# A change to a kernel

A Trainium2 kernel in raw Bass. Each change is traced through the code before it is run; then its result is given, and at the end why.

## The inputs

From the reference program:

~~~python
kernel_name = 'mk_dlrm_tower_d1_rec_r8_0f9653'
~~~

The reference program's inputs, by name, type and shape:

~~~text
dense_ctx: float32 [2048, 16]
ids: int32 [2048, 39]
tbl_0: float32 [125000, 16]
tbl_1: float32 [12500, 16]
tbl_2: float32 [1000, 16]
tbl_3: float32 [12500, 16]
tbl_4: float32 [12500, 16]
tbl_5: float32 [125000, 16]
tbl_6: float32 [125000, 16]
tbl_7: float32 [1250, 16]
tbl_8: float32 [1000, 16]
tbl_9: float32 [125000, 16]
tbl_10: float32 [1250, 16]
tbl_11: float32 [12500, 16]
tbl_12: float32 [12500, 16]
tbl_13: float32 [125000, 16]
tbl_14: float32 [1000, 16]
tbl_15: float32 [12500, 16]
tbl_16: float32 [1000, 16]
tbl_17: float32 [125000, 16]
tbl_18: float32 [1250, 16]
tbl_19: float32 [12500, 16]
tbl_20: float32 [1250, 16]
tbl_21: float32 [12500, 16]
tbl_22: float32 [1000, 16]
tbl_23: float32 [1250, 16]
tbl_24: float32 [1000, 16]
tbl_25: float32 [12500, 16]
tbl_26: float32 [125000, 16]
tbl_27: float32 [1250, 16]
tbl_28: float32 [1000, 16]
tbl_29: float32 [12500, 16]
tbl_30: float32 [125000, 16]
tbl_31: float32 [125000, 16]
tbl_32: float32 [1000, 16]
tbl_33: float32 [1250, 16]
tbl_34: float32 [1250, 16]
tbl_35: float32 [12500, 16]
tbl_36: float32 [1000, 16]
tbl_37: float32 [12500, 16]
tbl_38: float32 [125000, 16]
W_top1: float32 [272, 512]
b_top1: float32 [512]
W_top2: float32 [512, 256]
b_top2: float32 [256]
W_top3: float32 [256, 1]
L0_rec_W1: float32 [128, 39, 39]
L0_rec_b1: float32 [128]
L0_rec_W2: float32 [128, 128, 39]
L0_rec_b2: float32 [128]
~~~

## The kernel

This version passes the check below. Lines that stand in the diff are not repeated here, as marked.

~~~python
from contextlib import ExitStack
import concourse.bass as bass
from concourse import mybir
F32 = mybir.dt.float32
F32R = mybir.dt.float32r
I32 = mybir.dt.int32
ALU = mybir.AluOpType
ACT = mybir.ActivationFunctionType
AX = mybir.AxisListType
P = 128
M = 39
D = 16
S = 128
SHIFTS = (M + 1) // 2
PER = P // M
# ... lines 16 to 22 stand in the diff
RING = 5
SLOTS = QUAD * NB
ACT_BANKS = (0, 3, 5, 7)
BLOCKS = [min(BANK, M - BANK * n) for n in range(NB)]
ACT_BLOCKS = [BLOCKS[n] if n in ACT_BANKS else 0 for n in range(NB)]
DVE_BLOCKS = [0 if n in ACT_BANKS else BLOCKS[n] for n in range(NB)]
NA = sum(ACT_BLOCKS)
NF = sum(DVE_BLOCKS)
ACT_UPTO = [sum(ACT_BLOCKS[:n + 1]) for n in range(NB)]
DVE_UPTO = [sum(DVE_BLOCKS[:n + 1]) for n in range(NB)]
LEAVES = NA + 1
ADDS = 5
SETS = 4
LAG = 2
PAIR = 2 * D
QUADS = PAIR // QUAD
# ... lines 39 to 53 stand in the diff
        def sem(name):
            return ctx.enter_context(nc.semaphore(name))
        w2h = sb("w2h", [P, M * S], F32R)
        w2l = sb("w2l", [P, M * S], F32R)
        leaves = sb("leaves", [P, SETS, LEAVES, S])
        leaves_flat = leaves[:].rearrange("p a b c -> p (a b c)")
        w2f = leaves_flat[:, 0:M * S]
        w1c = sb("w1c", [P, KT, S])
        w1t = sb("w1t", [P, KT, S])
        ident = sb("ident", [P, P])
        b1c = sb("b1c", [P, 1])
# ... lines 65 to 72 stand in the diff
        x1h = sb("x1h", [P, 2, QUAD * P], F32R)
# ... lines 74 to 91 stand in the diff
        b_in = sem("b_in")
        mlp_in = sem("mlp_in")
# ... lines 94 to 106 stand in the diff
        x1_sum = sem("x1_sum")
        x1_set = sem("x1_set")
        high_set = sem("high_set")
        low_set = sem("low_set")
        z1q_set = sem("z1q_set")
        z1_set = sem("z1_set")
        bank_full = sem("bank_full")
        fma = sem("fma")
# ... lines 115 to 122 stand in the diff
        m_r1 = sem("m_r1")
        m_h2 = sem("m_h2")
# ... lines 125 to 133 stand in the diff
            if isinstance(v, int) and v <= 0:
                return
            eng.wait_ge(s, v)
        def iterations(eng, body):
            body(0, True, False)
# ... lines 139 to 148 stand in the diff
            sp.dma_start(w1t[0:KR, 1:KT, :], w1b[:, 1:KT, :]).then_inc(w1_in, 16)
            sp.dma_start(b1c[:, :], b1.rearrange("(p a) -> p a", a=1)).then_inc(b_in, 16)
            sp.dma_start(w2f, w2).then_inc(w2_in, 16)
            sp.dma_start(b2r[:, :], b2.rearrange("(a s) -> a s", a=1).broadcast_to([P, S])).then_inc(b_in, 16)
            sp.dma_start(wt1s[:, 0:2, :], wt1[0:2 * P, :].rearrange("(k p) n -> p k n", p=P)).then_inc(mlp_in, 16)
            sp.dma_start(wt1s[0:DN, 2, :], wt1[2 * P:2 * P + DN, :]).then_inc(mlp_in, 16)
            sp.dma_start(wt2s[:, :, :], wt2.rearrange("(k p) n -> p k n", p=P)).then_inc(mlp_in, 16)
# ... lines 156 to 171 stand in the diff
            pool.wait_ge(set_up, 1)
            pool.affine_select(out=ident[:, :], in_=ident[:, :], compare_op=ALU.not_equal, fill=1.0, base=0,
                               pattern=[[-1, P]], channel_multiplier=1).then_inc(set_up, 1)
            def gather(u, f0, f1):
                for f in range(f0, f1):
                    pool.indirect_dma_start(
                        out=emb[:, u, f * D:(f + 1) * D], out_offset=None, in_=tables[f],
                        in_offset=bass.IndirectOffsetOnAxis(ap=idx[:, u, f:f + 1], axis=0)).then_inc(gathered[u], 16)
            def body(it, first, last):
                for t in range(PAIR):
                    u, d = divmod(t, D)
                    ahead = 1 if d < EARLY else 2
                    blk = u + ahead
                    v = blk % 2
                    if not (last and blk > 1):
                        if d == EARLY:
                            wait(pool, idx_in[v], it, 16, 16 * (blk // 2 + 1))
                            wait(pool, x0_set, it, 2, blk - 1)
                    if d == D - 2:
                        wait(pool, z1q_set, it, QUADS, (u + 1) * 4)
                        wait(pool, z1_set, it, 2, u)
                        pool.tensor_tensor(z1q[:, u, 0:2, :], z1q[:, u, 0:2, :], z1q[:, u, 2:4, :], ALU.add).then_inc(z1h, 1)
                        wait(pool, z1h, it, 2, u + 1)
                        pool.tensor_tensor(z1q[:, u, 0, :], z1q[:, u, 0, :], z1q[:, u, 1, :], ALU.add).then_inc(z1_set, 1)
                    r = t % SETS
                    wait(pool, scaled, it, PAIR * NA, (t + 1) * NA)
                    wait(pool, fma, it, PAIR * NF, (t + 1) * NF)
                    steps = [(leaves[:, r, 0:8, :], leaves[:, r, 8:16, :]),
                             (leaves[:, r, 0:4, :], leaves[:, r, 4:8, :]),
                             (leaves[:, r, 0:2, :], leaves[:, r, 2:4, :]),
                             (leaves[:, r, 0, :], leaves[:, r, 1, :]),
                             (leaves[:, r, 0, :], leaves[:, r, 16, :])]
                    for k, (a, b) in enumerate(steps):
                        if k:
                            wait(pool, tree, it, PAIR * ADDS, t * ADDS + k)
                        pool.tensor_tensor(a, a, b, ALU.add).then_inc(tree, 1)
                    if not (last and blk > 1):
                        done = M - 15 if ahead == 2 else -15
                        gather(v, GATHERS[d] - done, GATHERS[d + 1] - done)
            pool.wait_ge(idx_in[0], 16)
            gather(0, 0, M)
            pool.wait_ge(idx_in[1], 16)
            gather(1, 0, 15)
            iterations(pool, body)
        @block.scalar
        def _(act):
            def arrange(it, u, blk):
                wait(act, gathered[u], it, 16 * M, 16 * M * (blk // 2 + 1))
# ... lines 220 to 241 stand in the diff
                act.activation(x1f[:, q % 2, :], ps[:, X1, :], ACT.Relu, bias=b1c[:, :]).then_inc(x1_set, 1)
# ... lines 243 to 260 stand in the diff
                            wait(act, bank_full, it, PAIRB, t * NB + n + 1)
                        for k in range(ACT_BLOCKS[n]):
                            a = (ACT_UPTO[n - 1] if n else 0) + k
                            m = n * BANK + k
                            slot = LEAVES - 1 if a == 0 else a - 1
                            act.activation(leaves[:, r, slot, :], ps[:, n % RING, k * S:(k + 1) * S], ACT.Copy,
                                           scale=x0[:, u, d, m:m + 1]).then_inc(scaled, 1)
                        s = (t % QUAD) * NB + n
# ... lines 269 to 320 stand in the diff
                wait(dve, bank_full, it, PAIRB, (q - 1) * SLOTS)
# ... lines 322 to 328 stand in the diff
                blk, d = divmod(t, D)
# ... lines 330 to 336 stand in the diff
                    dve.scalar_tensor_tensor(out=acc, in0=total, scalar=0.0, in1=acc, op0=ALU.max,
                                             op1=ALU.add).then_inc(x2_set, 1)
            def body(it, first, last):
                for t in range(PAIR):
                    u, d = divmod(t, D)
                    r = t % SETS
                    for n in range(NB):
                        if DVE_BLOCKS[n]:
                            wait(dve, bank_full, it, PAIRB, t * NB + n + 1)
                        for k in range(DVE_BLOCKS[n]):
                            f = (DVE_UPTO[n - 1] if n else 0) + k
                            m = n * BANK + k
                            own = leaves[:, r, LEAVES - 2 + f % 2, :]
                            start = own
                            if f == 0:
                                start = b2r[:, :]
                            elif f == 1:
                                wait(dve, scaled, it, PAIR * NA, t * NA + 1)
                            else:
                                wait(dve, fma, it, PAIR * NF, t * NF + f - 1)
                            dve.scalar_tensor_tensor(out=own, in0=ps[:, n % RING, k * S:(k + 1) * S],
                                                     scalar=x0[:, u, d, m:m + 1], in1=start,
                                                     op0=ALU.mult, op1=ALU.add).then_inc(fma, 1)
                        s = (t % QUAD) * NB + n
# ... lines 361 to 366 stand in the diff
                            multiply(it, q, (s - 5) // 3)
                        if s == 31:
                            split_x1(it, q)
# ... lines 370 to 431 stand in the diff
                            wait(pe, low_set, it, QUADS, q)
                            wait(pe, high_set, it, QUADS, q)
                        g = t * NB + n - RING
                        tt, nn = divmod(g, NB)
                        if nn in ACT_BANKS:
                            wait(pe, scaled, it, PAIR * NA, tt * NA + ACT_UPTO[nn])
                        else:
                            wait(pe, fma, it, PAIR * NF, tt * NF + DVE_UPTO[nn])
                        par, at = (t // QUAD) % 2, (t % QUAD) * P
                        hi, lo = x1h[:, par, at:at + P], x1l[:, par, at:at + P]
                        w = slice(n * BANK * S, (n * BANK + BLOCKS[n]) * S)
                        dst = ps[:, n % RING, 0:BLOCKS[n] * S]
                        pe.matmul(dst, hi, w2h[:, w], start=True, stop=False)
                        pe.matmul(dst, hi, w2l[:, w], start=False, stop=False)
# ... lines 446 to 496 stand in the diff
    from concourse.bass_utils import run_bass_kernel_spmd
    a = {k: np.asarray(v) for k, v in inputs.items()}
# ... lines 499 to 509 stand in the diff
    }
    arrays = {n: np.ascontiguousarray(x) for n, x in arrays.items()}
    nc = bacc.Bacc("TRN2", target_bir_lowering=False, num_devices=1)
# ... lines 513 to 519 stand in the diff
~~~

## The check

Each version is built for the chip and then run in the instruction-level simulator with its race detector on. The run must end, and the outputs must be finite and agree with the reference within bounds. A version can fail by a data race, a semaphore race, a deadlock, NaN or inf, wrong values, a read of memory that it has not written, or a refusal by the build. The simulator fills memory that was never written with NaN and refuses most reads of bytes that still belong to an earlier tile.

## Change 1, to the kernel above

~~~diff
--- before.py
+++ after.py
@@ -16,7 +16,10 @@
 KT = -(-SHIFTS // PER)
 KR = PER * M
 WIDE = M + SHIFTS - 1
-WINS = PER - 1 + SHIFTS
+LOW = 64
+TURNED = LOW + 1
+XR = LOW + WIDE
+USES = KT + 2
 QUAD = 4
 BANK = 4
 NB = -(-M // BANK)
@@ -39,15 +42,13 @@
 PAIRB = PAIR * NB
 EARLY = 9
 GATHERS = [(M - 15) * d // EARLY for d in range(EARLY + 1)] + [M - 15 + 15 * (d - EARLY) // (D - EARLY) for d in range(EARLY + 1, D + 1)]
-def cin_kernel(nc, tables, ids, dense_t, w1a, w1b, b1, w2, b2, wt1, bt1, wt2, bt2, wt3, out):
+def cin_kernel(nc, tables, ids, dense_t, sel, w1a, w1b, b1, w2, b2, wt1, bt1, wt2, bt2, wt3, out):
     B = ids.shape[0]
     NBLK = B // P
     ITERS = NBLK // 2
     DN = dense_t.shape[0]
     N1 = wt1.shape[1] // P
     N2 = wt2.shape[1] // P
-    CH = 512
-    NCH = B // CH
     with ExitStack() as ctx:
         def sb(name, shape, dt=F32):
             return ctx.enter_context(nc.sbuf_tensor(name, shape, dt))
@@ -65,8 +66,10 @@
         b2r = sb("b2r", [P, S])
         idx = sb("idx", [P, 2, M], I32)
         emb = sb("emb", [P, 2, M * D])
-        x0 = sb("x0", [P, 2, D, WIDE])
-        win = sb("win", [P, QUAD, WINS * M])
+        x0 = sb("x0", [P, 2, D, TURNED])
+        xs = sb("xs", [XR, QUAD * P], F32R)
+        sels = sb("sels", [XR, (KT + 1) * KR], F32R)
+        self_ = sb("self", [XR, (KT + 1) * KR])
         fac = sb("fac", [P, 2, QUAD * P])
         pair = sb("pair", [P, KT, QUAD * P])
         x1f = sb("x1f", [P, 2, QUAD * P])
@@ -74,18 +77,16 @@
         x1l = sb("x1l", [P, 2, QUAD * P], F32R)
         z1q = sb("z1q", [P, 2, QUAD, P])
         z2p = sb("z2p", [P, 2, S])
-        z1 = sb("z1", [P, NBLK, P])
-        z2 = sb("z2", [P, NBLK, S])
         wt1s = sb("wt1s", [P, 3, N1 * P])
         wt2s = sb("wt2s", [P, N1, N2 * P])
         wt3s = sb("wt3s", [P, N2])
         bt1s = sb("bt1s", [P, N1])
         bt2s = sb("bt2s", [P, N2])
-        dts = sb("dts", [DN, B])
-        yrow = pair[0:1, :, :].rearrange("p a b -> p (a b)")[:, 0:B]
-        z2t = leaves_flat[:, 0:2 * CH].rearrange("p (a c) -> p a c", a=2)
-        h1 = leaves_flat[:, 2 * CH:(2 + 2 * N1) * CH].rearrange("p (a m c) -> p a m c", a=2, m=N1)
-        h2 = leaves_flat[:, (2 + 2 * N1) * CH:(2 + 2 * N1 + 2 * N2) * CH].rearrange("p (a m c) -> p a m c", a=2, m=N2)
+        dts = sb("dts", [DN, 2, P])
+        z2t = sb("z2t", [S, P])
+        h1 = sb("h1", [P, N1, P])
+        h2 = sb("h2", [P, N2, P])
+        yrow = sb("yrow", [1, 2, P])
         ps = ctx.enter_context(nc.psum_tensor("ps", [P, 8, 512], F32))
         TR, X1 = RING, RING + 2
         w1_in = sem("w1_in")
@@ -94,13 +95,18 @@
         w2_in = sem("w2_in")
         set_up = sem("set_up")
         w1_zero = sem("w1_zero")
+        xs_zero = sem("xs_zero")
         w1_sum = sem("w1_sum")
         w2_high = sem("w2_high")
         w2_low = sem("w2_low")
         idx_in = [sem("idx_in0"), sem("idx_in1")]
         gathered = [sem("gathered0"), sem("gathered1")]
         x0_set = sem("x0_set")
-        win_set = sem("win_set")
+        sel_in = sem("sel_in")
+        sel_set = sem("sel_set")
+        dense_in = [sem("dense_in0"), sem("dense_in1")]
+        hi0_set = sem("hi0_set")
+        lo0_set = sem("lo0_set")
         turned = sem("turned")
         fac_set = sem("fac_set")
         pair_set = sem("pair_set")
@@ -115,8 +121,6 @@
         scaled = sem("scaled")
         tree = sem("tree")
         x2_set = sem("x2_set")
-        z1_out = [sem("z1_out0"), sem("z1_out1")]
-        z2_out = [sem("z2_out0"), sem("z2_out1")]
         m_turn = sem("m_turn")
         m_z2t = sem("m_z2t")
         m_h1 = sem("m_h1")
@@ -125,9 +129,9 @@
         m_r2 = sem("m_r2")
         m_y = sem("m_y")
         m_yc = sem("m_yc")
-        y_out = sem("y_out")
+        y_out = [sem("y_out0"), sem("y_out1")]
         z1h = sem("z1h")
-        MLP_LOADS = 7
+        MLP_LOADS = 6
         block = ctx.enter_context(nc.Block())
         def wait(eng, s, it, per, k):
             v = it * per + k
@@ -139,10 +143,14 @@
             with eng.Fori(1, ITERS - 1) as it:
                 body(it, False, False)
             body(ITERS - 1, False, True)
+        out_rows = out.rearrange("(k b) a -> k (b a)", b=P)
         @block.sync
         def _(sp):
             for u in range(2):
                 sp.dma_start(idx[:, u, :], ids[u * P:(u + 1) * P, :]).then_inc(idx_in[u], 16)
+            sp.dma_start(self_[:, :], sel).then_inc(sel_in, 16)
+            for u in range(2):
+                sp.dma_start(dts[:, u, :], dense_t[:, u * P:(u + 1) * P]).then_inc(dense_in[u], 16)
             sp.dma_start(w1c[0:KR, :, :], w1a).then_inc(w1_in, 16)
             sp.wait_ge(w1_zero, 1)
             sp.dma_start(w1t[M:KR, 0, :], w1b[M:KR, 0, :]).then_inc(w1_in, 16)
@@ -156,16 +164,23 @@
             sp.dma_start(wt3s[:, :], wt3).then_inc(mlp_in, 16)
             sp.dma_start(bt1s[:, :], bt1).then_inc(mlp_in, 16)
             sp.dma_start(bt2s[:, :], bt2).then_inc(mlp_in, 16)
-            sp.dma_start(dts[:, :], dense_t).then_inc(mlp_in, 16)
             def body(it, first, last):
                 for u in range(2):
+                    if not first or u == 1:
+                        blk = u - 1
+                        v = blk % 2
+                        wait(sp, m_yc, it, 2, blk + 1)
+                        sp.dma_start(out_rows[bass.ds(it * 2 + blk, 1), :], yrow[0:1, v, :]).then_inc(y_out[v], 16)
+                        if not (last and u == 1):
+                            sp.dma_start(dts[:, v, :], dense_t[:, bass.ds((it * 2 + blk + 2) * P, P)]).then_inc(dense_in[v], 16)
                     if not last:
                         wait(sp, gathered[u], it, 16 * M, 16 * M)
                         sp.dma_start(idx[:, u, :], ids[bass.ds((it * 2 + u + 2) * P, P), :]).then_inc(idx_in[u], 16)
             iterations(sp, body)
-            sp.wait_ge(m_yc, NCH)
-            sp.dma_start(out.rearrange("b a -> a b"), yrow[:, :]).then_inc(y_out, 16)
-            sp.wait_ge(y_out, 16)
+            sp.wait_ge(m_yc, NBLK)
+            sp.dma_start(out_rows[NBLK - 1:NBLK, :], yrow[0:1, 1, :]).then_inc(y_out[1], 16)
+            for u in range(2):
+                sp.wait_ge(y_out[u], 16 * ITERS)
         @block.gpsimd
         def _(pool):
             pool.memset(ident[:, :], 0.0).then_inc(set_up, 1)
@@ -220,22 +235,14 @@
                 wait(act, fma, it, PAIR * NF, (blk - 1) * D * NF)
                 src = emb[:, u, :].rearrange("p (f d) -> p d f", d=D)
                 act.copy(x0[:, u, :, 0:M], src)
-                act.copy(x0[:, u, :, M:WIDE], src[:, :, 0:WIDE - M]).then_inc(x0_set, 1)
-            def windows(it, q, i):
-                blk, quad = divmod(q, 4)
-                if i == 0:
-                    wait(act, x0_set, it, 2, blk + 1)
-                    wait(act, turned, it, QUADS * (KT + 1), q * (KT + 1))
-                x = x0[:, blk % 2, quad * QUAD + i, 0:1]
-                row = [list(e) for e in x.ap][0]
-                src = [bass.AP(tensor=x.tensor, offset=x.offset, ap=[row, [step, n], [1, M]])
-                       for step, n in ((0, PER - 1), (1, SHIFTS))]
-                act.copy(win[:, i, 0:(PER - 1) * M].rearrange("p (k i) -> p k i", i=M), src[0]).then_inc(win_set, 1)
-                act.copy(win[:, i, (PER - 1) * M:].rearrange("p (k i) -> p k i", i=M), src[1]).then_inc(win_set, 1)
+                act.copy(x0[:, u, :, M:TURNED], src[:, :, 0:TURNED - M]).then_inc(x0_set, 1)
+            def high_x0(it, q):
+                wait(act, turned, it, QUADS * USES, q * USES + 1)
+                act.copy(xs[0:WIDE, :], ps[0:WIDE, TR + q * USES % 2, :]).then_inc(hi0_set, 1)
             def factor(it, q):
-                wait(act, turned, it, QUADS * (KT + 1), q * (KT + 1) + 1)
+                wait(act, turned, it, QUADS * USES, q * USES + 2)
                 wait(act, pair_set, it, QUADS * KT, (q - 1) * KT)
-                act.copy(fac[0:KR, q % 2, :], ps[0:KR, TR, :]).then_inc(fac_set, 1)
+                act.copy(fac[0:KR, q % 2, :], ps[0:KR, TR + (q * USES + 1) % 2, :]).then_inc(fac_set, 1)
             def relu_x1(it, q):
                 wait(act, x1_sum, it, QUADS, q + 1)
                 wait(act, z1q_set, it, QUADS, q - 1)
@@ -243,18 +250,22 @@
                 wait(act, x1_set, it, QUADS, q + 1)
                 wait(act, bank_full, it, PAIRB, (q - 1) * SLOTS)
                 act.copy(x1h[:, q % 2, :], x1f[:, q % 2, :]).then_inc(high_set, 1)
-            def keep_sums(it, blk):
-                u = blk % 2
-                wait(act, z1_set, it, 2, blk + 1)
-                act.dma_start(z1[:, bass.ds(it * 2 + blk, 1), :], z1q[:, u, 0:1, :]).then_inc(z1_out[u], 16)
-                wait(act, x2_set, it, PAIR, (blk + 1) * D)
-                act.dma_start(z2[:, bass.ds(it * 2 + blk, 1), :], z2p[:, u:u + 1, :]).then_inc(z2_out[u], 16)
+            def relu_h1(it, blk):
+                wait(act, m_h1, it, 2, blk + 1)
+                for m in range(N1):
+                    act.activation(h1[:, m, :], ps[:, X1, m * P:(m + 1) * P], ACT.Relu, bias=bt1s[:, m:m + 1]).then_inc(m_r1, 1)
+            def relu_h2(it, blk):
+                wait(act, m_h2, it, 2, blk + 1)
+                for m in range(N2):
+                    act.activation(h2[:, m, :], ps[:, X1, m * P:(m + 1) * P], ACT.Relu, bias=bt2s[:, m:m + 1]).then_inc(m_r2, 1)
+            def copy_y(it, blk):
+                wait(act, m_y, it, 2, blk + 1)
+                wait(act, y_out[blk % 2], it, 16, 16 * (blk // 2))
+                act.copy(yrow[0:1, blk % 2, :], ps[0:1, X1, 0:P]).then_inc(m_yc, 1)
             def body(it, first, last):
                 for t in range(PAIR):
                     u, d = divmod(t, D)
                     r = t % SETS
-                    if d == 3 and not (first and u == 0):
-                        keep_sums(it, u - 1)
                     wait(act, x2_set, it, PAIR, t - SETS + 1)
                     for n in range(NB):
                         if ACT_BLOCKS[n]:
@@ -269,52 +280,52 @@
                         q = t // QUAD + 1
                         if d == EARLY and n == 5 and not (last and u == 1):
                             arrange(it, (u + 1) % 2, u + 1)
-                        if s in range(26, 38, 3) and not (last and q + 1 >= QUADS):
-                            windows(it, q + 1, (s - 26) // 3)
+                        if s == 34 and not (last and q + 1 >= QUADS):
+                            high_x0(it, q + 1)
+                        if not (first and u == 0):
+                            if (q % 4, s) == (2, 0):
+                                relu_h1(it, u - 1)
+                            if (q % 4, s) == (2, 4):
+                                relu_h2(it, u - 1)
+                            if (q % 4, s) == (2, 8):
+                                copy_y(it, u - 1)
                         if last and q == QUADS:
                             continue
                         if s == 2:
                             factor(it, q)
                         if s == 30:
                             relu_x1(it, q)
+            act.wait_ge(sel_in, 16)
+            act.copy(sels[:, :], self_[:, :]).then_inc(sel_set, 1)
             act.wait_ge(w2_in, 16)
             act.copy(w2h[:, :], w2f).then_inc(w2_high, 1)
+            act.wait_ge(b_in, 32)
+            act.wait_ge(xs_zero, 1)
             arrange(0, 0, 0)
-            act.wait_ge(b_in, 32)
-            for i in range(QUAD):
-                windows(0, 0, i)
+            high_x0(0, 0)
             factor(0, 0)
-            for i in range(QUAD):
-                windows(0, 1, i)
+            high_x0(0, 1)
             relu_x1(0, 0)
             act.wait_ge(w2_low, 1)
+            act.wait_ge(mlp_in, 16 * MLP_LOADS)
             iterations(act, body)
-            keep_sums(ITERS - 1, 1)
-            def relu_h2(n):
-                for m in range(N2):
-                    act.wait_ge(m_h2, n * N2 + m + 1)
-                    if n >= 2:
-                        act.wait_ge(m_y, n - 1)
-                    act.activation(h2[:, n % 2, m, :], ps[:, TR + m, :], ACT.Relu, bias=bt2s[:, m:m + 1]).then_inc(m_r2, 1)
-            for n in range(NCH):
-                for m in range(N1):
-                    act.wait_ge(m_h1, n * N1 + m + 1)
-                    if n >= 2:
-                        act.wait_ge(m_h2, (n - 1) * N2)
-                    act.activation(h1[:, n % 2, m, :], ps[:, m, :], ACT.Relu, bias=bt1s[:, m:m + 1]).then_inc(m_r1, 1)
-                if n:
-                    relu_h2(n - 1)
-            relu_h2(NCH - 1)
+            relu_h1(ITERS - 1, 1)
+            relu_h2(ITERS - 1, 1)
+            copy_y(ITERS - 1, 1)
         @block.vector
         def _(dve):
             def multiply(it, q, t):
                 rows = KR if t < KT - 1 else (SHIFTS - PER * (KT - 1)) * M
-                wait(dve, turned, it, QUADS * (KT + 1), q * (KT + 1) + t + 2)
+                wait(dve, turned, it, QUADS * USES, q * USES + t + 3)
                 if t == 0:
                     wait(dve, fac_set, it, QUADS, q + 1)
                     wait(dve, x1_sum, it, QUADS, q)
-                dve.tensor_tensor(pair[0:rows, t, :], ps[0:rows, TR + (t + 1) % 2, :], fac[0:rows, q % 2, :],
+                dve.tensor_tensor(pair[0:rows, t, :], ps[0:rows, TR + (q * USES + t + 2) % 2, :], fac[0:rows, q % 2, :],
                                   ALU.mult).then_inc(pair_set, 1)
+            def low_x0(it, q):
+                wait(dve, hi0_set, it, QUADS, q + 1)
+                dve.tensor_tensor(xs[LOW:XR, :], ps[0:WIDE, TR + q * USES % 2, :], xs[0:WIDE, :].bitcast(F32),
+                                  ALU.subtract).then_inc(lo0_set, 1)
             def split_x1(it, q):
                 blk, quad = divmod(q, 4)
                 wait(dve, high_set, it, QUADS, q + 1)
@@ -322,7 +333,7 @@
                 dve.tensor_tensor(x1l[:, q % 2, :], x1f[:, q % 2, :], x1h[:, q % 2, :].bitcast(F32),
                                   ALU.subtract).then_inc(low_set, 1)
                 if quad == 0:
-                    wait(dve, z1_out[blk % 2], it, 16, 16 * (blk // 2))
+                    wait(dve, m_h1, it, 2, blk - 1)
                 dve.tensor_reduce(z1q[:, blk % 2, quad, :], x1f[:, q % 2, :].rearrange("p (d b) -> p b d", d=QUAD),
                                   AX.X, ALU.add).then_inc(z1q_set, 1)
             def finish(it, t):
@@ -330,7 +341,7 @@
                 wait(dve, tree, it, PAIR * ADDS, (t + 1) * ADDS)
                 total, acc = leaves[:, t % SETS, 0, :], z2p[:, blk % 2, :]
                 if d == 0:
-                    wait(dve, z2_out[blk % 2], it, 16, 16 * (blk // 2))
+                    wait(dve, m_turn, it, 2, blk - 1)
                     dve.tensor_scalar(acc, total, 0.0, None, ALU.max).then_inc(x2_set, 1)
                 else:
                     wait(dve, x2_set, it, PAIR, t)
@@ -361,6 +372,10 @@
                         q = t // QUAD + 1
                         if n == 5 and not (first and t < LAG):
                             finish(it, t - LAG)
+                        if s == 35 and not (last and q + 1 >= QUADS):
+                            low_x0(it, q + 1)
+                        if (q % 4, s) == (1, 35) and not (first and u == 0):
+                            copy_z2t(it, u - 1)
                         if last and q == QUADS:
                             continue
                         if s in range(5, 5 + 3 * KT, 3):
@@ -370,62 +385,100 @@
                 if last:
                     for t in range(PAIR - LAG, PAIR):
                         finish(it, t)
+            def copy_z2t(it, blk):
+                wait(dve, m_turn, it, 2, blk + 1)
+                dve.tensor_copy(z2t[:, :], ps[:, X1, 0:P]).then_inc(m_z2t, 1)
             dve.memset(w1t[0:KR, 0, :], 0.0).then_inc(w1_zero, 1)
+            dve.memset(xs[:, :].bitcast(F32), 0.0).then_inc(xs_zero, 1)
             dve.wait_ge(w1_in, 48)
             dve.tensor_tensor(w1c[0:KR, :, :], w1c[0:KR, :, :], w1t[0:KR, :, :], ALU.add).then_inc(w1_sum, 1)
             dve.wait_ge(w2_high, 1)
             dve.tensor_tensor(w2l[:, :], w2f, w2h[:, :].bitcast(F32), ALU.subtract).then_inc(w2_low, 1)
             dve.wait_ge(b_in, 32)
+            low_x0(0, 0)
             for t in range(KT):
                 multiply(0, 0, t)
+            low_x0(0, 1)
             split_x1(0, 0)
             iterations(dve, body)
-            def copy_y(n):
-                dve.wait_ge(m_y, n + 1)
-                dve.tensor_copy(yrow[0:1, n * CH:(n + 1) * CH], ps[0:1, X1, :]).then_inc(m_yc, 1)
-            dve.wait_ge(z2_out[0], 16 * ITERS)
-            dve.wait_ge(z2_out[1], 16 * ITERS)
-            for n in range(NCH):
-                dve.wait_ge(m_turn, n + 1)
-                if n >= 2:
-                    dve.wait_ge(m_h1, (n - 1) * N1)
-                dve.tensor_copy(z2t[:, n % 2, :], ps[:, 4, :]).then_inc(m_z2t, 1)
-                if n:
-                    copy_y(n - 1)
-            copy_y(NCH - 1)
+            copy_z2t(ITERS - 1, 1)
         @block.tensor
         def _(pe):
-            def turn(it, q, g):
+            def turn(it, q):
+                blk, quad = divmod(q, 4)
+                wait(pe, x0_set, it, 2, blk + 1)
+                wait(pe, pair_set, it, QUADS * KT, q * KT - 1)
+                for i in range(QUAD):
+                    mm = pe.transpose(ps[0:TURNED, TR + q * USES % 2, i * P:(i + 1) * P], x0[:, blk % 2, quad * QUAD + i, :],
+                                      ident[:, :])
+                mm.then_inc(turned, 1)
+            def select(it, q, g):
+                rows = KR if g < KT else (SHIFTS - PER * (KT - 1)) * M
                 if g == 0:
-                    wait(pe, win_set, it, QUADS * QUAD * 2, (q + 1) * QUAD * 2)
-                if g < 2:
-                    wait(pe, pair_set, it, QUADS * KT, (q - 1) * KT + KT - 1 + g)
+                    wait(pe, lo0_set, it, QUADS, q + 1)
+                    wait(pe, pair_set, it, QUADS * KT, q * KT)
                 elif g == 2:
                     wait(pe, fac_set, it, QUADS, q + 1)
-                else:
+                elif g > 2:
                     wait(pe, pair_set, it, QUADS * KT, q * KT + g - 2)
-                first = 0 if g == 0 else PER * g - 1
-                n = min(PER, WINS - first)
-                for i in range(QUAD):
-                    mm = pe.transpose(ps[0:n * M, TR + g % 2, i * P:(i + 1) * P], win[:, i, first * M:(first + n) * M],
-                                      ident[:, :])
-                mm.then_inc(turned, 1)
+                pe.matmul(ps[0:rows, TR + (q * USES + 1 + g) % 2, :], sels[:, g * KR:g * KR + rows], xs[:, :], start=True,
+                          stop=True).then_inc(turned, 1)
             def contract(it, q, t):
                 rows = KR if t < KT - 1 else (SHIFTS - PER * (KT - 1)) * M
                 wait(pe, pair_set, it, QUADS * KT, q * KT + t + 1)
                 if t == 0:
                     wait(pe, x1_set, it, QUADS, q)
+                    if q % 4 == 2:
+                        wait(pe, m_yc, it, 2, q // 4)
                 mm = pe.matmul(ps[:, X1, :], w1c[0:rows, t, :], pair[0:rows, t, :], start=(t == 0), stop=(t == KT - 1))
                 if t == KT - 1:
                     mm.then_inc(x1_sum, 1)
+            def turn_z2(it, blk):
+                wait(pe, x2_set, it, PAIR, (blk + 1) * D)
+                wait(pe, x1_set, it, QUADS, blk * 4 + 6)
+                pe.transpose(ps[:, X1, 0:P], z2p[:, blk % 2, :], ident[:, :]).then_inc(m_turn, 1)
+            def layer1(it, blk):
+                u = blk % 2
+                wait(pe, m_z2t, it, 2, blk + 1)
+                wait(pe, z1_set, it, 2, blk + 1)
+                wait(pe, dense_in[u], it, 16, 16 * (blk // 2 + 1))
+                zin = [(wt1s[:, 0, :], z1q[:, u, 0, :]), (wt1s[:, 1, :], z2t[:, :]), (wt1s[0:DN, 2, :], dts[:, u, :])]
+                for m in range(N1):
+                    for k, (w, x) in enumerate(zin):
+                        mm = pe.matmul(ps[:, X1, m * P:(m + 1) * P], w[:, m * P:(m + 1) * P], x, start=(k == 0), stop=(k == 2))
+                mm.then_inc(m_h1, 1)
+            def layer2(it, blk):
+                wait(pe, m_r1, it, 2 * N1, (blk + 1) * N1)
+                for m in range(N2):
+                    for k in range(N1):
+                        mm = pe.matmul(ps[:, X1, m * P:(m + 1) * P], wt2s[:, k, m * P:(m + 1) * P], h1[:, k, :],
+                                       start=(k == 0), stop=(k == N1 - 1))
+                mm.then_inc(m_h2, 1)
+            def layer3(it, blk):
+                wait(pe, m_r2, it, 2 * N2, (blk + 1) * N2)
+                for k in range(N2):
+                    mm = pe.matmul(ps[0:1, X1, 0:P], wt3s[:, k:k + 1], h2[:, k, :], start=(k == 0), stop=(k == N2 - 1))
+                mm.then_inc(m_y, 1)
             def body(it, first, last):
                 for t in range(PAIR):
+                    u = t // D
                     for n in range(NB):
                         s = (t % QUAD) * NB + n
                         q = t // QUAD + 1
+                        if s == 32 and not (last and q + 1 >= QUADS):
+                            turn(it, q + 1)
+                        if not (first and u == 0):
+                            if (q % 4, s) == (1, 33):
+                                turn_z2(it, u - 1)
+                            if (q % 4, s) == (1, 38):
+                                layer1(it, u - 1)
+                            if (q % 4, s) == (2, 2):
+                                layer2(it, u - 1)
+                            if (q % 4, s) == (2, 6):
+                                layer3(it, u - 1)
                         if not (last and q == QUADS):
                             if s in range(1, 1 + 3 * (KT + 1), 3):
-                                turn(it, q, (s - 1) // 3)
+                                select(it, q, (s - 1) // 3)
                             if s in range(10, 10 + 3 * KT, 3):
                                 contract(it, q, (s - 10) // 3)
                         if s == 0:
@@ -446,51 +499,21 @@
                         pe.matmul(dst, lo, w2h[:, w], start=False, stop=True).then_inc(bank_full, 1)
             pe.wait_ge(set_up, 2)
             pe.wait_ge(w1_sum, 1)
+            pe.wait_ge(sel_set, 1)
+            turn(0, 0)
             for g in range(KT + 1):
-                turn(0, 0, g)
-            for t in range(KT):
-                contract(0, 0, t)
+                select(0, 0, g)
+                if g > 1:
+                    contract(0, 0, g - 2)
+            contract(0, 0, KT - 1)
+            turn(0, 1)
             pe.wait_ge(w2_low, 1)
+            pe.wait_ge(mlp_in, 16 * MLP_LOADS)
             iterations(pe, body)
-            pe.wait_ge(x2_set, NBLK * D)
-            pe.wait_ge(mlp_in, 16 * MLP_LOADS)
-            for u in range(2):
-                pe.wait_ge(z1_out[u], 16 * ITERS)
-                pe.wait_ge(z2_out[u], 16 * ITERS)
-            def upper(n):
-                pe.wait_ge(m_r1, (n + 1) * N1)
-                for m in range(N2):
-                    if n:
-                        pe.wait_ge(m_r2, (n - 1) * N2 + m + 1)
-                    for k in range(N1):
-                        mm = pe.matmul(ps[:, TR + m, :], wt2s[:, k, m * P:(m + 1) * P], h1[:, n % 2, k, :],
-                                       start=(k == 0), stop=(k == N1 - 1))
-                    mm.then_inc(m_h2, 1)
-                pe.wait_ge(m_r2, (n + 1) * N2)
-                if n:
-                    pe.wait_ge(m_yc, n)
-                for k in range(N2):
-                    mm = pe.matmul(ps[0:1, X1, :], wt3s[:, k:k + 1], h2[:, n % 2, k, :], start=(k == 0), stop=(k == N2 - 1))
-                mm.then_inc(m_y, 1)
-            for n in range(NCH):
-                if n:
-                    pe.wait_ge(m_z2t, n)
-                for i in range(CH // P):
-                    mm = pe.transpose(ps[:, 4, i * P:(i + 1) * P], z2[:, n * (CH // P) + i, :], ident[:, :])
-                mm.then_inc(m_turn, 1)
-                pe.wait_ge(m_z2t, n + 1)
-                zin = [(wt1s[:, 0, :], z1[:, n * (CH // P):(n + 1) * (CH // P), :]),
-                       (wt1s[:, 1, :], z2t[:, n % 2, :]),
-                       (wt1s[0:DN, 2, :], dts[:, n * CH:(n + 1) * CH])]
-                for m in range(N1):
-                    if n:
-                        pe.wait_ge(m_r1, (n - 1) * N1 + m + 1)
-                    for k, (w, x) in enumerate(zin):
-                        mm = pe.matmul(ps[:, m, :], w[:, m * P:(m + 1) * P], x, start=(k == 0), stop=(k == 2))
-                    mm.then_inc(m_h1, 1)
-                if n:
-                    upper(n - 1)
-            upper(NCH - 1)
+            turn_z2(ITERS - 1, 1)
+            layer1(ITERS - 1, 1)
+            layer2(ITERS - 1, 1)
+            layer3(ITERS - 1, 1)
 def kernel(**inputs):
     import numpy as np
     import concourse.bacc as bacc
@@ -499,11 +522,14 @@
     i = np.tile(np.arange(M), PER)[:, None]
     k = (np.arange(KR) // M)[:, None] + PER * np.arange(KT)[None, :]
     j = (i + k) % M
-    i = np.broadcast_to(i, j.shape)
+    row = np.arange(XR)[:, None, None] % LOW
+    kk = np.concatenate([np.zeros((KR, 1), int), k], axis=1).T
+    sel = (row == kk[None] + i[:, 0]) * np.ones(1, np.float32)
     w1 = a["L0_rec_W1"].transpose(1, 2, 0)
     arrays = {f"tbl_{f}": a[f"tbl_{f}"] for f in range(M)}
     arrays |= {
-        "ids": a["ids"], "dense_t": a["dense_ctx"].T, "w1a": w1[i, j], "w1b": w1[j, i], "b1": a["L0_rec_b1"],
+        "ids": a["ids"], "dense_t": a["dense_ctx"].T, "sel": sel.reshape(XR, -1),
+        "w1a": w1[i, j], "w1b": w1[j, i], "b1": a["L0_rec_b1"],
         "w2": a["L0_rec_W2"].transpose(1, 2, 0).reshape(S, M * S), "b2": a["L0_rec_b2"],
         "wt1": a["W_top1"], "bt1": a["b_top1"].reshape(-1, P).T, "wt2": a["W_top2"],
         "bt2": a["b_top2"].reshape(-1, P).T, "wt3": a["W_top3"].reshape(-1, P).T,
@@ -513,7 +539,7 @@
     ap = {n: nc.dram_tensor(n, x.shape, mybir.dt.from_np(x.dtype), kind="ExternalInput").ap() for n, x in arrays.items()}
     out = nc.dram_tensor("y", (a["ids"].shape[0], 1), F32, kind="ExternalOutput").ap()
     tables = [ap[f"tbl_{f}"] for f in range(M)]
-    cin_kernel(nc, tables, *(ap[n] for n in ("ids", "dense_t", "w1a", "w1b", "b1", "w2", "b2", "wt1", "bt1", "wt2",
+    cin_kernel(nc, tables, *(ap[n] for n in ("ids", "dense_t", "sel", "w1a", "w1b", "b1", "w2", "b2", "wt1", "bt1", "wt2",
                                              "bt2", "wt3")), out)
     r = run_bass_kernel_spmd(nc, [arrays], core_ids=[0])
     return r.results[0]["y"]
~~~

### Trace

1. The diff, hunk by hunk.
   - Constants: `WINS` goes; `LOW`, `TURNED`, `XR` and `USES` arrive. M=39, so PER=3, SHIFTS=20, KT=7, KR=117, WIDE=58, TURNED=65, XR=122, USES=9, NB=10, SLOTS=40, QUADS=8, TR=5, X1=7.
   - Buffers: `win`, `z1` and `z2` go; `xs`, `sels`, `self_`, a two-slot `dts`, `z2t`, `h1`, `h2` and `yrow` arrive.
   - Semaphores: `xs_zero`, `sel_in`, `sel_set`, `dense_in`, `hi0_set`, `lo0_set` and two `y_out` arrive; `win_set`, `z1_out` and `z2_out` go; MLP_LOADS is 6.
   - SP: dense blocks and output rows move inside the loop.
   - ACT: `windows` becomes `high_x0`; `keep_sums` becomes `relu_h1`, `relu_h2` and `copy_y` in bank 7.
   - DVE: `low_x0` and `copy_z2t` arrive; guards become `m_h1` and `m_turn`.
   - PE: `turn` becomes one transpose set plus eight `select` matmuls; the MLP (`turn_z2`, `layer1..3`) runs per block in bank 7, with a tail for the last block.
   - Host: `sel` is built and passed.

2. Space and new operands. `xs` is 2048 bytes per partition, `sels` and `self_` 3744 each, `x0` 8320. With the large old buffers (`w2h`, `w2l` 19968 each, `leaves` 34816, `pair` 14336) this stays far under the limit. `low_x0` has one PSUM and one SBUF input, both starting at partition 0, and writes 64..121. The Trainium skill allows VectorE at most one tensor input from PSUM, so that form is legal. What fp32r asks of odd column counts such as 117 the Trainium skill does not say, so nothing rests on it.

3. Are unwritten rows of `xs` read? `select` reads all 122 rows. `dve.memset(xs[:, :].bitcast(F32), 0.0)` covers rows 58..63, ACT writes 0..57 and DVE 64..121. ACT waits on `xs_zero` first. Selection indices reach at most 19+38=57, so the padding contributes zero.

4. Banks 5 and 6. Use number 9q is the turn, 9q+1+g is select g. Turn q reuses the bank of use 9q-2, which is select 6 of q-1, read by multiply 5: its count is 7q-1, matching `q * KT - 1`. Select 0 follows multiply 6 (count 7q). Select 1 follows the turn's readers, covered by `lo0_set` at g=0. Select 2 waits on `fac_set`; select 3 waits for 7q+1. Multiply t needs `turned` at 9q+t+3, which is exactly select t+1. Consistent.

5. Could `xs` be overwritten under a select? `high_x0(q+1)` waits for `turned` at 9(q+1)+1, an increment of the turn issued behind select 7 of q. The skill states that MATMULs complete in program order, so that order holds.

6. `x0` now has PE as a reader. `arrange` for block b rewrites the slot of b-2. ACT has by then run `high_x0` for quad 4b-5, the last one of b-2, which waited for its turn. The `fma` wait covers DVE. No gap.

7. SP, with `blk = u - 1`. At it=0, u=1 it waits for m_yc 1, then sends row 0 and loads dense block 2. The idx load for block 3 follows, needed by Pool at t=25, while block 0's `copy_y` sits at t=20. At it=1, u=0, m_yc 2 gives row 1 and dense block 3. For blk=-1 `copy_y` waits for 16(it-1) on `y_out[1]`, the number of earlier odd rows. Final counts are 16*ITERS on each. These balance.

8. The removed guards. `z1q` for block b is rewritten after `m_h1` reaches b-1, meaning block b-2's layer 1. `z2p` waits for `m_turn` at b-1, the transpose of b-2. Both are the right reader.

9. Bank 7 inside the loop. For u=1, blk=0: `turn_z2` at q=5, s=33 waits for `x1_set` at blk*4+6 = 6. ACT's `relu_x1(it, 5)` at s=30 brings it to 6. DVE copies at s=35, layer 1 follows at s=38, `relu_h1` in the next quad at s=0, layer 2 at s=2, `relu_h2` at 4, layer 3 at 6, `copy_y` at 8. `contract` at s=10 with q=6 waits for m_yc 1. For u=0, blk=-1, the `x1_set` target is 8it+2, reached by `relu_x1(it, 1)`. These waits are met.

10. Does the tail call meet the same wait? It is `turn_z2(ITERS - 1, 1)`, and the line is `wait(pe, x1_set, it, QUADS, blk * 4 + 6)`. The target is 8(ITERS-1) + 10 = 8*ITERS + 2.
    - The only increment is in `relu_x1`: `ACT.Relu, bias=b1c[:, :]).then_inc(x1_set, 1)`.
    - It runs once in the prologue (q=0), and in each body for q=1..8 at s=30, except that `if last and q == QUADS: continue` drops q=8 of the last body.
    - The total is 1 + 8*ITERS - 1 = 8*ITERS.
    - With ITERS=2, for example, the target is 18 and the total 16. For the last block no quads 1 of a following block exist, so no relu can supply the missing two.

11. Is the wait skipped or met otherwise? `wait` returns early only for an integer v <= 0, and `iterations` ends with the integer ITERS-1, so the tail's v is a positive integer. After its loop ACT runs `relu_h1(ITERS - 1, 1)`, which waits for `m_h1`; that needs PE past `turn_z2`. DVE's `copy_z2t(ITERS - 1, 1)` waits for `m_turn`, also from PE. SP waits for `m_yc` at NBLK. All four stand behind one unreachable count.

12. Remaining places: MLP loads number six (two `wt1s`, then `wt2s`, `wt3s`, `bt1s`, `bt2s`), so 96 is reached. In the prologue PE's turn, selects and contracts interleave with ACT's `factor` and DVE's `multiply` without a cycle. In bank 7 the accumulation groups of layers 1 and 2 follow one another, each finished before the next start flag.

13. Weighing. Banks 5 to 7, `xs`, `x0` and the block buffers come out ordered, and no earlier fault showed in the printed lines. The tail wait for 8*ITERS + 2 against 8*ITERS increments is independent of schedule. The forecast is that the loop completes, then PE stops before the last block's `z2` transpose and the run never ends.

Verdict before the run: it deadlocks (chance of passing: 3 in 100).

### Result

The version deadlocked.

~~~text
DeadlockException: Deadlock detected!
simulate(): machine quiescent with 14 timeline(s) still parked — deadlock:
  The program has branches, so an instruction said to be still to come may never run.
  Core 0: PE is stuck at I-18698 (Matmult, kernel.py:439): x1_set (Sem125) is 64 and must be >= 66. Everything found on this core that adds to it has run; ACT I-5044 (Activation, kernel.py:249) is the last in program order.
  Core 0: ACT is stuck at I-5148 (Activation, kernel.py:256): m_h1 (Sem137) is 15 and must be >
~~~

## Trying a fix

Step 10 found it. PE's line in the message, `x1_set` at 64 against 66, is its 8*ITERS against 8*ITERS + 2 with ITERS=8. ACT's line, cut after `m_h1` 15, is the follow-on stall. The tail should ask for quad 7's relu.

~~~diff
--- before.py
+++ after.py
@@ -436,5 +436,5 @@
             def turn_z2(it, blk):
                 wait(pe, x2_set, it, PAIR, (blk + 1) * D)
-                wait(pe, x1_set, it, QUADS, blk * 4 + 6)
+                wait(pe, x1_set, it, QUADS, min(blk * 4 + 6, QUADS))
                 pe.transpose(ps[:, X1, 0:P], z2p[:, blk % 2, :], ident[:, :]).then_inc(m_turn, 1)
             def layer1(it, blk):
~~~

Inside the loop blk is -1 or 0, so the targets stay 2 and 6. In the tail blk is 1 and the target becomes 64, the count of the last relu that reads bank 7 before the transpose overwrites it. Tail counts for `m_yc`, `dense_in`, `z1_set` and `y_out` also balance. The remaining risk is a wrong value or a race in the MLP tail, which the stall kept from running; that weighs little. Chance of passing: 90 in 100.

The patched version passed the check.

The pass, in the simulator and not on a chip, confirms that the last block's MLP completes with right values. The patch cures the fault: PE still waits for the last relu that reads bank 7 before `turn_z2` writes it. The loop's targets are unchanged, so no overlap and no part of the change is given up. The tail call could equally have passed its own target.

## Why change 1 failed

A wait for more than all increments supply is never met; code and message together show it. Before the change no tail wait counted on a later quad: the MLP ran after the loop, transposed into bank 4, and waited for `x2_set` at `NBLK * D`, which the loop supplies in full. A chip would be harmed too, though not run: the Trainium skill's page on debugging hangs lists an unsatisfiable semaphore wait as a cause of hangs.

The trace in hindsight. Step 10 decided it, and step 11 showed that ACT, DVE and SP wait behind the same count. The printed part of the message does not name DVE or SP, so for those two step 11 rests on the code.

One false detail, in step 3: "Selection indices reach at most 19+38=57". The host table `sel` goes to 20+38=58, since `k` runs to 2+18. Only the columns that `select` reads stop at 57, because its last group takes 78. The closure holds.

The recounted targets in steps 4, 7, 8 and 9 agree with the code. The patched version's pass supports the remaining orderings of steps 3 to 9 in the simulator only.

To carry over. When a pipelined stage is also called once after the loop, put the last block's values into each of its semaphore targets and compare them with all increments ever issued, less those skipped on the last trip.
